# A change to a kernel

A Trainium2 kernel in raw Bass. Each change is traced through the code before it is run; then its result is given, and at the end why.

## The inputs

The reference program's inputs, by name, type and shape:

~~~text
x: float32 [4, 256, 256]
fside_BxS2xS2_0: float32 [4, 256, 256]
ctx_1024: float32 [4, 256, 128]
mask_BxS2_bf1: bool [4, 256]
L0_ffn_w1: float32 [704, 256]
L0_ffn_w2: float32 [704, 256]
L0_ffn_w3: float32 [256, 704]
L1_xattn_Wq: float32 [256, 2048]
L1_xattn_Wk: float32 [128, 1024]
L1_xattn_Wv: float32 [128, 1024]
L1_xattn_Wo: float32 [2048, 256]
L1_ffn_router_weight: float32 [8, 256]
L1_ffn_sh_gate: float32 [1024, 256]
L1_ffn_sh_up: float32 [1024, 256]
L1_ffn_sh_down: float32 [256, 1024]
L1_ffn_r_gate: float32 [128, 256]
L1_ffn_r_up: float32 [128, 256]
L1_ffn_r_down: float32 [256, 128]
~~~

## The kernel

This version passes the check below. Parts that the changes do not touch are left out, as marked.

~~~python
from contextlib import ExitStack
import concourse.bass as bass
from concourse import mybir
F32 = mybir.dt.float32
F32R = mybir.dt.float32r
BF16 = mybir.dt.bfloat16
U8 = mybir.dt.uint8
ALU = mybir.AluOpType
ACT = mybir.ActivationFunctionType
AX = mybir.AxisListType
P = 128
NB, T, D = 4, 256, 256
NT, ND = T // P, D // P
I = 128
H, DH = 16, 128
PAIRS = H // 2
BIT = 704
BIT_FULL = BIT // P
BIT_REST = BIT - BIT_FULL * P
BIT_CHUNKS = BIT_FULL + 1
INTER, ROUTED = 1024, 128
FFN = INTER + ROUTED
FFN_CHUNKS = FFN // P
NR = 8
LN_EPS, Q_EPS, BIT_EPS = 1e-5, 1e-6, 1e-8
QMAX = 127.0
MAGIC = 1.5 * 2.0 ** 23
MASKED = 1e30
SCALE = float(DH) ** -0.5
LINKS = 30
ATT_UNITS = 2 * PAIRS
WQ_LOADS = 4
FFN_UNITS = 6
def build(nc, x_in, gu_in, guT_in, ctx_in, ctxT_in, mask_in, w12T_in, w3T_in, wqT_in, wkT_in,
          wvT_in, wo_in, routerT_in, gateT_in, upT_in, downT_in, out):
    with ExitStack() as ctx:
        def sb(name, shape, dt=F32, stack=ctx):
            return stack.enter_context(nc.sbuf_tensor(name, shape, dt))
        def sem(name):
            return ctx.enter_context(nc.semaphore(name))
        bank = {n: ctx.enter_context(nc.psum_tensor("bank_" + n, [P, 512], F32))
                for n in ("qa", "s0", "s1", "pt", "u", "o", "x0", "x1")}
        CHUNK_BANKS = (bank["s0"], bank["s1"], bank["pt"])
        NEXT_BANKS = (bank["x1"], bank["u"], bank["pt"])
        PREP_BANKS = (bank["qa"], bank["o"])
# ... lines 46 to 62 left out
        RAW, HI, LO = (gate_raw, up_raw, down_raw), (gate_hi, up_hi, down_hi), (gate_lo, up_lo, down_lo)
# ... lines 64 to 79 left out
        xn = sb("xn", [P, NT, D])
        xt_hi = sb("xt_hi", [P, ND, T], F32R)
        xt_lo = sb("xt_lo", [P, ND, T], F32R)
# ... lines 83 to 135 left out
        S = {}
# ... lines 137 to 155 left out
        def f32(ap):
            return ap.bitcast(F32)
        def ffn_unit(u, tensors):
            which, half = u // 2, u % 2
            t = tensors[which]
            if which < 2:
                return t[:, half, :]
            n = FFN_CHUNKS * D // 2
            return t[:, :, :].rearrange("p c d -> p (c d)")[:, half * n:(half + 1) * n]
# ... lines 165 to 167 left out
            def expert_weights(b):
                if not (isinstance(b, int) and b == 0):
                    sp.wait_ge(S["q_rounded"], 2 * b)
                    sp.wait_ge(S["ctx_lo"], b)
                sp.dma_start(gu[:, :, :], gu_in[b].rearrange("(o p) d -> p o d", p=P)).then_inc(S["gu_in"], 16)
                sp.dma_start(cx[:, :, :], ctx_in[b].rearrange("(o p) d -> p o d", p=P)).then_inc(S["cx_in"], 16)
                sp.dma_start(cxT[:, :], ctxT_in[b]).then_inc(S["cx_in"], 16)
                sp.dma_start(mask8[:, :], mask_in[b].partition_broadcast(P)).then_inc(S["mask_in"], 16)
            def turned_expert_weights(b, done):
                sp.dma_start(guT[:, b, :, :], guT_in[b].rearrange("(k p) o -> p k o", p=P)).then_inc(S[done], 16)
            def x_rows(dram, b):
                return dram[b].rearrange("(t p) d -> p t d", p=P)
            def store(b):
                sp.wait_ge(S["ffn_x"], b + 1)
                sp.dma_start(x_rows(out, b), x[:, b, :, :]).then_inc(S["out_done"], 16)
# ... lines 183 to 221 left out
        def _(pe):
            def split_mm(out_ap, w_hi, w_lo, r_hi, r_lo, start, stop):
                passes = [(w_hi, r_hi), (w_hi, r_lo), (w_lo, r_hi)]
                passes = [(w, r) for w, r in passes if w is not None and r is not None]
                for n, (w, r) in enumerate(passes):
                    last = pe.matmul(out_ap, w, r, start=start and n == 0, stop=stop and n == len(passes) - 1,
                                     skip_group_check=True)
                return last
            def turn_xn(dst):
                for t in range(NT):
                    for k in range(ND):
                        last = pe.transpose(dst[:, k * T + t * P:k * T + (t + 1) * P],
                                            xn[:, t, k * P:(k + 1) * P], ident[:, :])
                return last
            def q_turn_x0():
                pe.wait_ge(S["lnq_xn"], 1)
                turn_xn(bank["x0"]).then_inc(S["q0_xt"], 1)
            def q_turn_next():
                pe.wait_ge(S["q_wscale"], 2)
                pe.wait_ge(S["next_xn"], 1)
                for b in range(1, NB):
# ... lines 243 to 247 left out
            def q_spread(b, s):
                pe.wait_ge(S["q_diag"], 2 * b + s + 1)
                w = 512 if s == 0 else 256
                dst = bank["x0"] if s == 0 else bank["x1"]
                pe.matmul(dst[:, 0:w], ones[:, :], dg[:, 0:w // P, :].rearrange("p a c -> p (a c)"),
                          start=True, stop=True).then_inc(S["q_spread"], 1)
# ... lines 254 to 265 left out
            def q_product(b, s):
                pe.wait_ge(S["q_bf"], 2 * b + s + 1)
                if s == 0:
                    pe.wait_ge(S["q_bf_w"], b + 1)
                for t in range(NT):
                    if s == 0:
                        for k in range(ND):
                            last = pe.matmul(bank["x0"][:, t * D:(t + 1) * D], qT[:, k, t * P:(t + 1) * P],
                                             qT[:, 2 + k, :], start=(k == 0), stop=(k == ND - 1))
                    else:
                        last = pe.matmul(bank["x0"][:, t * D:(t + 1) * D], qT[:, 0, t * P:(t + 1) * P],
                                         qT[:, 1, :], start=True, stop=True)
                pe.wait_ge(S["q_wdiag"], 2 * b + s + 1)
                pe.matmul(bank["x1"][:, 0:D], ones[:, :], dg[:, 2:4, :].rearrange("p a c -> p (a c)"),
                          start=True, stop=True).then_inc(S["q_prod"], 1)
            def q_turn_act(b):
                pe.wait_ge(S["q_act"], b + 1)
                for t in range(NT):
                    last = pe.transpose(bank["x0"][:, t * P:(t + 1) * P], act1[:, t, :], ident[:, :])
                last.then_inc(S["q_xt"], 1)
            def q_piece(n, b):
                if n == 0:
                    q_spread(b, 0)
                elif n == 1:
                    q_turn_rounded(b, 0)
                elif n == 2:
                    q_product(b, 0)
                elif n == 3:
                    q_turn_act(b)
                elif n == 4:
                    q_spread(b, 1)
                elif n == 5:
                    q_turn_rounded(b, 1)
                elif n == 6:
                    q_product(b, 1)
            def bit_up(b, c):
                if c >= 3:
                    pe.wait_ge(S["bit_prod"], BIT_CHUNKS * b + c - 2)
                dst = CHUNK_BANKS[c % 3]
                if c < BIT_FULL:
                    sides = ((0, c * P), (T, BIT + BIT_REST + c * P))
                else:
                    sides = ((0, BIT_FULL * P),)
                first = True
                for at, col in sides:
                    for k in range(ND):
                        w = w12[:, k, col:col + P]
                        last = split_mm(dst[:, at:at + T], w, None, xt_hi[:, k, :], xt_lo[:, k, :], first, k == ND - 1)
                        first = False
                last.then_inc(S["bit_mm"], 1)
            def bit_down(b, c):
                if c == 0:
                    pe.wait_ge(S["w3_ready"], 2)
                pe.wait_ge(S["bit_hi"], BIT_CHUNKS * b + c + 1)
                pe.wait_ge(S["bit_lo"], BIT_CHUNKS * b + c + 1)
                rows = P if c < BIT_FULL else BIT_REST
                for t in range(NT):
                    for half in (act_hi, act_lo):
                        last = pe.matmul(bank["u"][:, t * D:(t + 1) * D], half[0:rows, c % 3, t * P:(t + 1) * P],
                                         w3[0:rows, c, :], start=(c == 0 and t == 0 and half is act_hi),
                                         stop=(c == BIT_CHUNKS - 1), skip_group_check=True)
                last.then_inc(S["bit_y"], 1)
            def bit_turn(b):
                pe.wait_ge(S["lnb_xn"], b + 1)
                turn_xn(bank["x0"]).then_inc(S["lnb_t"], 1)
            def bit_layer(b, between=None):
                pe.wait_ge(S["lnb_hi"], b + 1)
                pe.wait_ge(S["lnb_lo"], b + 1)
                for c in range(BIT_CHUNKS + 2):
                    if c < BIT_CHUNKS:
                        bit_up(b, c)
                    if c >= 2:
                        bit_down(b, c - 2)
                    if between is not None:
                        between(c)
            def att_turn(b):
                pe.wait_ge(S["lna_xn"], b + 1)
                turn_xn(bank["x0"]).then_inc(S["lna_t"], 1)
            def queries(b, h):
                p = h // 2
                if h % 2 == 0 and p >= 1:
                    pe.wait_ge(S["qa_l"], PAIRS * b + p)
                dst = bank["qa"][:, (h % 2) * T:(h % 2 + 1) * T]
                for k in range(ND):
                    last = split_mm(dst, a_hi[:, h, k, :], a_lo[:, h, k, :], xt_hi[:, k, :], xt_lo[:, k, :],
                                    k == 0, k == ND - 1)
                if h % 2 == 1:
                    last.then_inc(S["qa_mm"], 1)
            def scores(b, h):
                pe.wait_ge(S["qa_l"], PAIRS * b + h // 2 + 1)
                if h >= 2:
                    pe.wait_ge(S["s_min"], H * b + h - 1)
                dst = bank["s0"] if h % 2 == 0 else bank["s1"]
                ring, col = (h // 2) % 2, (h % 2) * T
                for t in range(NT):
                    cols = slice(col + t * P, col + (t + 1) * P)
                    last = split_mm(dst[:, t * T:(t + 1) * T], qa_hi[:, ring, cols], qa_lo[:, ring, cols],
                                    cxT_hi[:, :], cxT_lo[:, :], True, True)
                last.then_inc(S["s_mm"], 1)
            def turn_probs(b, h):
                pe.wait_ge(S["s_norm"], H * b + h + 1)
                if h >= 1:
                    pe.wait_ge(S["t_l"], H * b + h)
                for t in range(NT):
                    for s in range(2):
# ... lines 371 to 373 left out
            def mix(b, h):
                pe.wait_ge(S["t_l"], H * b + h + 1)
                if h >= 1:
                    pe.wait_ge(S["u_l"], H * b + h)
                for s in range(2):
                    last = split_mm(bank["u"][:, 0:T], cx_hi[:, s, :], cx_lo[:, s, :], pt_hi[:, s, :],
                                    pt_lo[:, s, :], s == 0, s == 1)
                last.then_inc(S["u_mm"], 1)
            def project(b, h):
                pe.wait_ge(S["u_l"], H * b + h + 1)
                for t in range(NT):
                    cols = slice(t * P, (t + 1) * P)
                    last = split_mm(bank["o"][:, t * D:(t + 1) * D], ut_hi[:, cols], ut_lo[:, cols],
                                    c_hi[:, h, :], c_lo[:, h, :], h == 0 and t == 0, h == H - 1)
                last.then_inc(S["o_mm"], 1)
            def attention(b, beside=None):
                for h in range(H):
                    turn_probs(b, h)
                    if h + 4 < H:
                        queries(b, h + 4)
                    if h + 2 < H:
                        scores(b, h + 2)
                    if beside is not None:
                        beside(h)
                    if h >= 1:
                        project(b, h - 1)
                    mix(b, h)
            def ffn_turn(b):
                pe.wait_ge(S["lnf_xn"], b + 1)
                turn_xn(bank["x0"]).then_inc(S["lnf_t"], 1)
            def route(b):
                pe.wait_ge(S["router_hi"], 1)
                pe.wait_ge(S["router_lo"], 1)
                pe.wait_ge(S["lnf_hi"], b + 1)
                pe.wait_ge(S["lnf_lo"], b + 1)
                for t in range(NT):
                    for k in range(ND):
# ... lines 411 to 437 left out
            def ffn_layer(b, last):
                route(b)
                pe.wait_ge(S["ffn_w_lo_pool"], FFN_UNITS // 2)
                pe.wait_ge(S["ffn_w_lo_dve"], FFN_UNITS // 2)
                for c in range(FFN_CHUNKS + 2):
                    if c < FFN_CHUNKS:
                        ffn_up(b, c)
                    if not last and c == FFN_CHUNKS:
                        pe.wait_ge(S["ffn_prod"], FFN_CHUNKS * b + FFN_CHUNKS - 2)
                        pe.wait_ge(S["ctx_lo"], b + 2)
                        scores(b + 1, 0)
                    if not last and c == FFN_CHUNKS + 1:
                        pe.wait_ge(S["ffn_prod"], FFN_CHUNKS * b + FFN_CHUNKS - 1)
                        scores(b + 1, 1)
                    if c == 2 and not last:
                        pe.wait_ge(S["bit_x"], b + 2)
                    if c >= 2:
                        ffn_down(b, c - 2)
                    if not last and c == 2:
                        att_turn(b + 1)
                    if not last and c in (5, 6):
                        if c == 5:
                            pe.wait_ge(S["lna_hi"], b + 2)
                            pe.wait_ge(S["lna_lo"], b + 2)
                        queries(b + 1, 2 * (c - 5))
                        queries(b + 1, 2 * (c - 5) + 1)
            Q_STEPS = {1: 0, 4: 1, 5: 2, 8: 3, 10: 4, 12: 5, 13: 6}
            def batch(b, last):
                def beside(h):
                    if h in Q_STEPS:
                        q_piece(Q_STEPS[h], b + 1)
                attention(b, None if last else beside)
                if not last:
                    bit_turn(b + 1)
                project(b, H - 1)
                if not last:
                    bit_layer(b + 1, lambda c: ffn_turn(b) if c == 3 else None)
                else:
                    ffn_turn(b)
                ffn_layer(b, last)
            def prep_unit(k):
                p = k // 2
                pe.wait_ge(S[("wq", "wo")[k % 2] + str(p * WQ_LOADS // PAIRS)], 16)
                if k < 2:
                    pe.wait_ge(S[("wk_in", "wv_in")[k]], 16)
                if k >= 2:
# ... lines 484 to 519 left out
            def beside_bit(c):
                if c < 3:
                    prep_unit(11 + c)
                if c == 1:
                    pe.wait_ge(S["next_read"], 1)
# ... lines 525 to 540 left out
        def _(act):
            def split_hi(dst, src, done, scale=1.0):
                act.activation(dst, src, ACT.Copy, scale=scale).then_inc(done, 1)
            def ln_hi(b, kind, dst):
                act.wait_ge(S[kind + "_t"], b + 1)
                split_hi(dst[:, :, :].rearrange("p k t -> p (k t)"), bank["x0"][:, :], S[kind + "_hi"])
            def q_tanh(b):
                act.wait_ge(S["q_hs"], b + 1)
                act.activation(qw[:, 0:NT, 0:I], hs[:, :, 0:I], ACT.Tanh, scale=0.5).then_inc(S["q_tanh"], 1)
            def q_round(b, s):
                act.wait_ge(S["q_scales"], 2 * b + s + 1)
                w = D if s == 0 else I
                for j in range(4):
                    last = act.activation(qw[:, j, 0:w], qw[:, j, 0:w], ACT.Copy, scale=qrecip[:, j:j + 1], bias=MAGIC)
                last.then_inc(S["q_rounded"], 1)
            def q_bf(b, s):
                act.wait_ge(S["q_turned"], 2 * b + s + 1)
                act.activation(qT[:, 0:2, :].rearrange("p a n -> p (a n)"), bank["x0"][:, :], ACT.Copy,
                               bias=-MAGIC).then_inc(S["q_bf"], 1)
            def q_wscale(b, s):
                act.wait_ge(S["q_prod"], 2 * b + s + 1)
                act.copy(wscale[:, :], bank["x1"][:, 0:D]).then_inc(S["q_wscale"], 1)
            def ctx_split_hi(b):
                act.wait_ge(S["cx_in"], 32 * (b + 1))
                act.copy(cx_hi[:, :, :], cx[:, :, :])
                act.copy(cxT_hi[:, :], cxT[:, :]).then_inc(S["ctx_hi"], 1)
            def queries_hi(b, p):
                act.wait_ge(S["qa_mm"], PAIRS * b + p + 1)
                split_hi(qa_hi[:, p % 2, :], bank["qa"][:, :], S["qa_h"])
            def exps(b, h):
                act.wait_ge(S["s_min"], H * b + h + 1)
                for t in range(NT):
                    row = prob[:, h % 2, t, :]
                    last = act.activation(row, row, ACT.Exp, scale=-1.0, bias=row_min[:, h % 2, t:t + 1],
                                          accum_out=row_sum[:, h % 2, t:t + 1])
                last.then_inc(S["s_exp"], 1)
            def probs_hi(b, h):
                act.wait_ge(S["t_mm"], H * b + h + 1)
                split_hi(pt_hi[:, :, :].rearrange("p s t -> p (s t)"), bank["pt"][:, :], S["t_h"])
            def mix_hi(b, h):
                act.wait_ge(S["u_mm"], H * b + h + 1)
                split_hi(ut_hi[:, :], bank["u"][:, 0:T], S["u_h"])
            def attention(b, last):
                for h in range(H):
                    if h >= 1:
                        mix_hi(b, h - 1)
                    probs_hi(b, h)
                    if h % 2 == 1 and h + 3 < H:
                        queries_hi(b, (h + 3) // 2)
                    if h + 2 < H:
                        exps(b, h + 2)
                    if last:
                        continue
                    if h == 3:
                        q_round(b + 1, 0)
                    if h == 4:
                        q_bf(b + 1, 0)
                    if h == 5:
                        q_wscale(b + 1, 0)
                    if h == 6:
                        q_tanh(b + 1)
                    if h == 11:
                        q_round(b + 1, 1)
                    if h == 12:
                        q_bf(b + 1, 1)
                    if h == 13:
                        q_wscale(b + 1, 1)
            def bit_sig(b, c):
                act.wait_ge(S["bit_mm"], BIT_CHUNKS * b + c + 1)
                src = CHUNK_BANKS[c % 3]
                if c < BIT_FULL:
                    act.activation(sig[:, c % 3, :], src[:, 0:T], ACT.Sigmoid).then_inc(S["bit_sig"], 1)
                else:
                    act.activation(sig[BIT_REST:P, c % 3, :], src[0:BIT_REST, 0:T], ACT.Sigmoid
                                   ).then_inc(S["bit_sig"], 1)
            def bit_high(b, c):
                act.wait_ge(S["bit_prod"], BIT_CHUNKS * b + c + 1)
                rows = P if c < BIT_FULL else BIT_REST
                act.copy(act_hi[0:rows, c % 3, :], act_raw[0:rows, c % 3, :]).then_inc(S["bit_hi"], 1)
            def ffn_high(b, c):
                act.wait_ge(S["ffn_prod"], FFN_CHUNKS * b + c + 1)
                act.copy(act_hi[:, c % 3, :], act_raw[:, c % 3, :]).then_inc(S["ffn_hi"], 1)
            def ffn_sig(b, c):
                act.wait_ge(S["ffn_mm"], FFN_CHUNKS * b + c + 1)
                act.activation(sig[:, c % 3, :], CHUNK_BANKS[c % 3][:, 0:T], ACT.Sigmoid).then_inc(S["ffn_sig"], 1)
            def batch(b, last):
                attention(b, last)
                if not last:
                    ln_hi(b + 1, "lnb", xt_hi)
                mix_hi(b, H - 1)
                if not last:
                    for c in range(4):
                        bit_sig(b + 1, c)
                        bit_high(b + 1, c)
                        if c == 1:
                            ctx_split_hi(b + 1)
                ln_hi(b, "lnf", yt_hi)
                if not last:
                    for c in range(4, BIT_CHUNKS):
                        bit_sig(b + 1, c)
                        bit_high(b + 1, c)
                for c in range(FFN_CHUNKS):
                    ffn_sig(b, c)
                    ffn_high(b, c)
                    if c == 1:
                        act.wait_ge(S["route_d"], b + 1)
                        act.activation(top_w[:, :, :], top_d[:, :, :], ACT.Sigmoid).then_inc(S["route_sig"], 1)
                    if not last:
                        if c == 3:
                            ln_hi(b + 1, "lna", xt_hi)
                        if c == 5:
                            queries_hi(b + 1, 0)
                        if c == 6:
                            queries_hi(b + 1, 1)
                if not last:
                    exps(b + 1, 0)
                    exps(b + 1, 1)
            def prep_hi(k):
                act.wait_ge(S["prep_mm"], k + 1)
                dst = (a_hi[:, 2 * (k // 2):2 * (k // 2) + 2, :, :].rearrange("p h s c -> p (h s c)") if k % 2 == 0 else
                       c_hi[:, 2 * (k // 2):2 * (k // 2) + 2, :].rearrange("p h d -> p (h d)"))
                split_hi(dst, PREP_BANKS[k % 2][:, :], S["prep_hi"], scale=-SCALE if k % 2 == 0 else 1.0)
            def ffn_weights_hi(u):
                act.wait_ge(S[f"ffn_w{u}"], 16)
                act.copy(ffn_unit(u, HI), ffn_unit(u, RAW)
                         ).then_inc(S["ffn_w_hi"], 1)
            def magnitudes(w, raw, k):
                act.activation(w, raw, ACT.Abs, accum_out=gsum[0:w.shape[0], k:k + 1]).then_inc(S["abs_done"], 1)
# ... lines 669 to 729 left out
        def _(pool):
            def power(b, kind):
                pool.wait_ge(S[kind + "_ve"], b + 1)
                pool.tensor_tensor(ln_rstd[:, :], ln_ve[:, :], half_exp[:, 1, 0, :], ALU.pow
                                   ).then_inc(S[kind + "_pow"], 1)
            def q_roots(b0, b1):
                for sign in range(2):
                    last = pool.tensor_tensor(root0[:, sign, b0:b1, :], ratio0[:, sign, b0:b1, :],
                                              half_exp[:, sign, b0:b1, :], ALU.pow)
                last.then_inc(S["q_roots"], 1)
            def lnq_power(b0, b1):
                pool.wait_ge(S["lnq_ve"], 1 if b0 == 0 else 2)
                pool.tensor_tensor(lnq_rstd[:, b0:b1, :], lnq_rstd[:, b0:b1, :], half_exp[:, 1, b0:b1, :], ALU.pow
                                   ).then_inc(S["lnq_pow"], 1)
            def q_spread_diagonals(b, s):
                if s == 0:
                    pool.wait_ge(S["q_sis"], b + 1)
                    columns = [sis[:, i, k:k + 1] for i in range(2) for k in range(ND)]
                else:
                    pool.wait_ge(S["q_ratio"], b + 1)
                    pool.tensor_tensor(sis[:, :, 0], ratio1[:, :], half_exp[:, :, 0, 0], ALU.pow
                                       ).then_inc(S["q_root"], 1)
                    pool.wait_ge(S["q_root"], b + 1)
                    columns = [sis[:, i, 0:1] for i in range(2)]
                pool.nop(nofuse=True)
                for j, column in enumerate(columns):
                    last = pool.tensor_scalar(dg[:, j, :], ident[:, :], column, 1.0, ALU.mult, ALU.mult)
                last.then_inc(S["q_diag"], 1)
            def q_scale_diagonals(b, s):
                pool.wait_ge(S["q_scales"], 2 * b + s + 1)
                pool.nop(nofuse=True)
                for j in (2, 3):
                    last = pool.tensor_scalar(dg[:, j, :], ident[:, :], qscale[:, s, j:j + 1], 1.0, ALU.mult, ALU.mult)
                last.then_inc(S["q_wdiag"], 1)
            def q_gate_up(b):
                pool.wait_ge(S["q_hs"], b + 1)
                pool.tensor_tensor(act1[:, :, :], hs[:, :, 0:I], hs[:, :, I:2 * I], ALU.mult).then_inc(S["q_gu"], 1)
            def q_act(b):
                pool.wait_ge(S["q_gu"], b + 1)
                pool.wait_ge(S["q_sigm"], b + 1)
                pool.tensor_tensor(act1[:, :, :], act1[:, :, :], qw[:, 0:NT, 0:I], ALU.mult).then_inc(S["q_act"], 1)
            def normalise(b, h):
                pool.wait_ge(S["s_inv"], H * b + h + 1)
                pool.nop(nofuse=True)
                for t in range(NT):
                    row = prob[:, h % 2, t, :]
                    last = pool.tensor_scalar(row, row, row_inv[:, h % 2, t:t + 1], valid_b[:, 0:1],
                                              ALU.mult, ALU.mult)
                last.then_inc(S["s_norm"], 1)
            def bit_low(b, c):
                pool.wait_ge(S["bit_hi"], BIT_CHUNKS * b + c + 1)
                rows = P if c < BIT_FULL else BIT_REST
                pool.tensor_tensor(act_lo[0:rows, c % 3, :], act_raw[0:rows, c % 3, :],
                                   f32(act_hi[0:rows, c % 3, :]), ALU.subtract).then_inc(S["bit_lo"], 1)
            def ffn_low(b, c):
                pool.wait_ge(S["ffn_hi"], FFN_CHUNKS * b + c + 1)
                pool.tensor_tensor(act_lo[:, c % 3, :], act_raw[:, c % 3, :], f32(act_hi[:, c % 3, :]),
                                   ALU.subtract).then_inc(S["ffn_lo"], 1)
            def batch(b, last):
                for h in range(H):
                    if h + 1 < H:
                        normalise(b, h + 1)
                    if last:
                        continue
                    if h == 0:
                        q_spread_diagonals(b + 1, 0)
                    if h == 3:
                        q_scale_diagonals(b + 1, 0)
                    if h == 6:
                        q_gate_up(b + 1)
                    if h == 7:
                        q_act(b + 1)
                    if h == 9:
                        q_spread_diagonals(b + 1, 1)
                    if h == 11:
                        q_scale_diagonals(b + 1, 1)
                    if h == 14:
                        power(b + 1, "lnb")
                power(b, "lnf")
                if not last:
                    for c in range(BIT_CHUNKS):
                        bit_low(b + 1, c)
                    power(b + 1, "lna")
                for c in range(FFN_CHUNKS):
                    ffn_low(b, c)
                if not last:
                    normalise(b + 1, 0)
            pool.memset(ones[:, :], 1.0).then_inc(S["consts"], 1)
            pool.memset(gsum[:, :], 0.0)
            pool.memset(half_exp[:, 0, :, :], 0.5)
# ... lines 820 to 845 left out
            def ffn_weights_lo(u):
                pool.wait_ge(S["ffn_w_hi"], u + 1)
                pool.tensor_tensor(ffn_unit(u, LO), ffn_unit(u, RAW), f32(ffn_unit(u, HI)), ALU.subtract
                                   ).then_inc(S["ffn_w_lo_pool"], 1)
# ... lines 850 to 861 left out
        def _(dve):
            links = {"base": 0, "n": 0}
            def link(ins):
                links["n"] += 1
                ins.then_inc(S["dve_self"], 1)
                dve.wait_ge(S["dve_self"], links["base"] + links["n"])
            def hold():
                dve.nop(nofuse=True)
            def ln_stats_of(b, kind):
                hold()
                for t in range(NT):
                    last = dve.bn_stats(ln_stats[:, t, :], x[:, b, t, :])
                link(last)
                hold()
                for t in range(NT):
                    last = dve.bn_aggr(ln_mv[:, t, :], ln_stats[:, t, :])
                link(last)
                dve.tensor_scalar(ln_ve[:, :], ln_mv[:, :, 1], LN_EPS, None, ALU.add).then_inc(S[kind + "_ve"], 1)
            def ln_apply(b, kind):
                dve.wait_ge(S[kind + "_pow"], b + 1)
                for t in range(NT):
                    last = dve.tensor_scalar(xn[:, t, :], x[:, b, t, :], ln_mv[:, t, 0:1], ln_rstd[:, t:t + 1],
                                             ALU.subtract, ALU.mult)
                last.then_inc(S[kind + "_xn"], 1)
            def ln_lo(b, kind, hi, lo):
                dve.wait_ge(S[kind + "_hi"], b + 1)
                dve.tensor_tensor(lo[:, :, :].rearrange("p k t -> p (k t)"), bank["x0"][:, :],
                                  f32(hi[:, :, :].rearrange("p k t -> p (k t)")), ALU.subtract
                                  ).then_inc(S[kind + "_lo"], 1)
            def lnq_stats_of(batches):
# ... lines 892 to 902 left out
                dve.tensor_scalar(lnq_rstd[:, rows, :], lnq_mv[:, rows, :, 1], LN_EPS, None, ALU.add
                                  ).then_inc(S["lnq_ve"], 1)
            def lnq_apply(b, dst):
                for t in range(NT):
                    last = dve.tensor_scalar(dst[:, t, :], x[:, b, t, :], lnq_mv[:, b, t, 0:1],
                                             lnq_rstd[:, b, t:t + 1], ALU.subtract, ALU.mult)
                return last
            def q_amax0_x(b, src):
                return dve.tensor_reduce(amax0[:, 0, b, :], src[:, :].rearrange("p (k t) -> p k t", k=ND), AX.X,
                                         ALU.max, apply_absolute_value=True)
            def q_amax0_w(b):
                return dve.tensor_reduce(amax0[:, 1, b, :], guT[:, b, :, :], AX.X, ALU.max,
                                         apply_absolute_value=True)
            def q_ratio0(b0, b1):
                ax, aw = amax0[:, 0, b0:b1, :], amax0[:, 1, b0:b1, :]
                link(dve.tensor_scalar(amax0[:, :, b0:b1, :], amax0[:, :, b0:b1, :], Q_EPS, None, ALU.max))
                link(dve.reciprocal(aw, aw))
                link(dve.tensor_tensor(ax, ax, aw, ALU.mult))
                for sign in range(2):
                    last = dve.tensor_scalar(ratio0[:, sign, b0:b1, :], ax, Q_EPS * Q_EPS, None, ALU.max)
                last.then_inc(S["q_ratio0"], 1)
            def q_take(b):
                if isinstance(b, int):
                    dve.wait_ge(S["q_roots"], 1)
                dve.tensor_copy(sis[:, :, :], root0[:, :, b, :]).then_inc(S["q_sis"], 1)
            def q_ratio1(b):
                dve.wait_ge(S["q_xt"], b + 1)
                link(dve.tensor_reduce(amax1[:, 0:1], bank["x0"][:, 0:T], AX.X, ALU.max, apply_absolute_value=True))
                link(dve.tensor_scalar(amax1[:, :], amax1[:, :], Q_EPS, None, ALU.max))
                link(dve.reciprocal(amax1[:, 1:2], amax1[:, 1:2]))
                link(dve.tensor_tensor(amax1[:, 0:1], amax1[:, 0:1], amax1[:, 1:2], ALU.mult))
                for sign in range(2):
                    last = dve.tensor_scalar(ratio1[:, sign:sign + 1], amax1[:, 0:1], Q_EPS * Q_EPS, None, ALU.max)
                last.then_inc(S["q_ratio"], 1)
            def q_ctx_amax(b):
                dve.wait_ge(S["cx_in"], 32 * (b + 1))
                dve.tensor_reduce(amax1[:, 1:2], cxT[:, :], AX.X, ALU.max, apply_absolute_value=True)
            def q_scaled_w(b, s):
                if s == 0:
                    dve.wait_ge(S["gu_in"], 16 * (b + 1))
                dve.wait_ge(S["q_spread"], 2 * b + s + 1)
                w = D if s == 0 else I
                s_row = (bank["x0"] if s == 0 else bank["x1"])[:, 0:w]
                for j in range(2):
                    dve.tensor_tensor(qw[:, 2 + j, 0:w], gu[:, j, :] if s == 0 else cx[:, j, :], s_row, ALU.mult)
            def q_scaled_x(b, s):
                w = D if s == 0 else I
                inv_row = (bank["x0"] if s == 0 else bank["x1"])[:, w:2 * w]
                for j in range(2):
                    last = dve.tensor_tensor(qw[:, j, 0:w], xn[:, j, :] if s == 0 else act1[:, j, :], inv_row, ALU.mult)
                link(last)
            def q_scales(b, s):
                w = D if s == 0 else I
                link(dve.tensor_reduce(rowmax[:, :], qw[:, :, 0:w], AX.X, ALU.max, apply_absolute_value=True))
                link(dve.tensor_scalar(qscale[:, s, :], rowmax[:, :], Q_EPS, 1.0 / QMAX, ALU.max, ALU.mult))
                dve.reciprocal(qrecip[:, :], qscale[:, s, :]).then_inc(S["q_scales"], 1)
            def q_bf_w(b):
                dve.wait_ge(S["q_turned"], 2 * b + 1)
                dve.tensor_scalar(qT[:, 2:4, :].rearrange("p a n -> p (a n)"), bank["x1"][:, :], -MAGIC, None, ALU.add
                                  ).then_inc(S["q_bf_w"], 1)
            def q_dequant(b, s):
                dve.wait_ge(S["q_wscale"], 2 * b + s + 1)
                for t in range(NT):
                    last = dve.scalar_tensor_tensor(out=hs[:, t, :], in0=bank["x0"][:, t * D:(t + 1) * D],
                                                    scalar=qscale[:, s, t:t + 1], in1=wscale[:, :],
                                                    op0=ALU.mult, op1=ALU.mult)
                return last
            def q_sigmoid(b):
                dve.wait_ge(S["q_tanh"], b + 1)
                e = qw[:, 0:NT, 0:I]
                dve.tensor_scalar(e, e, 0.5, 0.5, ALU.mult, ALU.add).then_inc(S["q_sigm"], 1)
            def q_residual(b):
                link(q_dequant(b, 1))
                link(dve.tensor_tensor(x[:, b, :, :], x[:, b, :, :], hs[:, :, :], ALU.add))
            def bit_act(b, c):
                n = BIT_CHUNKS * b + c + 1
                dve.wait_ge(S["bit_sig"], n)
                src, r = CHUNK_BANKS[c % 3], c % 3
                if c < BIT_FULL:
                    rows = P
                    last = dve.tensor_tensor(act_raw[:, r, :], sig[:, r, :], src[:, T:2 * T], ALU.mult)
                else:
                    rows = BIT_REST
                    last = dve.tensor_tensor(act_raw[0:rows, r, :], sig[rows:P, r, :], src[rows:P, 0:T], ALU.mult)
                last.then_inc(S["bit_prod"], 1)
            def add_bank(b, which, done):
                dve.tensor_tensor(x[:, b, :, :].rearrange("p t d -> p (t d)"), bank[which][:, :],
                                  x[:, b, :, :].rearrange("p t d -> p (t d)"), ALU.add).then_inc(S[done], 1)
            def bit_residual(b):
                dve.wait_ge(S["bit_y"], BIT_CHUNKS * (b + 1))
                add_bank(b, "u", "bit_x")
                dve.wait_ge(S["bit_x"], b + 1)
            def ctx_split_lo(b):
                dve.wait_ge(S["ctx_hi"], b + 1)
                dve.tensor_tensor(cx_lo[:, :, :], cx[:, :, :], f32(cx_hi[:, :, :]), ALU.subtract)
                dve.tensor_tensor(cxT_lo[:, :], cxT[:, :], f32(cxT_hi[:, :]), ALU.subtract).then_inc(S["ctx_lo"], 1)
            def mask_row(b):
                dve.wait_ge(S["mask_in"], 16 * (b + 1))
                dve.tensor_reduce(valid_b[:, :], mask8[:, :], AX.X, ALU.max)
                dve.tensor_scalar(masked[:, :], mask8[:, :], -MASKED, MASKED, ALU.mult, ALU.add
                                  ).then_inc(S["mask_row"], 1)
            def queries_lo(b, p):
                dve.wait_ge(S["qa_h"], PAIRS * b + p + 1)
                dve.tensor_tensor(qa_lo[:, p % 2, :], bank["qa"][:, :], f32(qa_hi[:, p % 2, :]), ALU.subtract
                                  ).then_inc(S["qa_l"], 1)
            def row_minima(b, h):
# ... lines 1009 to 1013 left out
                for t in range(NT):
                    last = dve.tensor_tensor_reduce(out=prob[:, h % 2, t, :], in0=src[:, t * T:(t + 1) * T],
                                                    in1=masked[:, :], scale=1.0, scalar=3.0e38, op0=ALU.add,
                                                    op1=ALU.min, accum_out=row_min[:, h % 2, t:t + 1])
                last.then_inc(S["s_min"], 1)
            def row_inverses(b, h):
                dve.wait_ge(S["s_exp"], H * b + h + 1)
                dve.reciprocal(row_inv[:, h % 2, :], row_sum[:, h % 2, :]).then_inc(S["s_inv"], 1)
            def probs_lo(b, h):
                dve.wait_ge(S["t_h"], H * b + h + 1)
                dve.tensor_tensor(pt_lo[:, :, :].rearrange("p s t -> p (s t)"), bank["pt"][:, :],
                                  f32(pt_hi[:, :, :].rearrange("p s t -> p (s t)")), ALU.subtract
                                  ).then_inc(S["t_l"], 1)
            def mix_lo(b, h):
                dve.wait_ge(S["u_h"], H * b + h + 1)
                dve.tensor_tensor(ut_lo[:, :], bank["u"][:, 0:T], f32(ut_hi[:, :]), ALU.subtract
                                  ).then_inc(S["u_l"], 1)
            def attention(b, beside):
                for h in range(H):
                    if h >= 1:
                        mix_lo(b, h - 1)
                    if h + 1 < H:
                        row_inverses(b, h + 1)
                    probs_lo(b, h)
                    if h + 2 < H:
                        row_minima(b, h + 2)
                    if h % 2 == 1 and h + 3 < H:
                        queries_lo(b, (h + 3) // 2)
                    beside(h)
            def ffn_act(b, c):
                n = FFN_CHUNKS * b + c + 1
                dve.wait_ge(S["ffn_sig"], n)
                src, r = CHUNK_BANKS[c % 3], c % 3
                link(dve.tensor_tensor(sig[:, r, :], sig[:, r, :], src[:, 0:T], ALU.mult))
                dve.tensor_tensor(act_raw[:, r, :], sig[:, r, :], src[:, T:2 * T], ALU.mult
                                  ).then_inc(S["ffn_prod"], 1)
# ... lines 1050 to 1058 left out
            def route_sum(b):
                dve.wait_ge(S["route_sig"], b + 1)
                link(dve.tensor_tensor(comb[:, :], top_w[:, :, 0], top_w[:, :, 1], ALU.add))
            def ffn_residual(b):
                dve.wait_ge(S["ffn_y"], FFN_CHUNKS * (b + 1))
                for t in range(NT):
                    last = dve.scalar_tensor_tensor(out=x[:, b, t, :], in0=bank["o"][:, t * D:(t + 1) * D],
                                                    scalar=comb[:, t:t + 1], in1=x[:, b, t, :],
                                                    op0=ALU.mult, op1=ALU.add)
                link(last)
                add_bank(b, "u", "ffn_x")
            def batch(b, last):
                nxt = b + 1
                def beside(h):
                    if last:
                        return
                    if h == 0:
                        q_take(nxt)
                        lnq_apply(nxt, xn)
                    elif h == 1:
                        q_scaled_w(nxt, 0)
                    elif h == 2:
                        q_scaled_x(nxt, 0)
                        q_scales(nxt, 0)
                    elif h == 3:
                        q_ctx_amax(nxt)
                    elif h == 4:
                        q_bf_w(nxt)
                    elif h == 6:
                        q_dequant(nxt, 0).then_inc(S["q_hs"], 1)
                    elif h == 7:
                        q_sigmoid(nxt)
                    elif h == 8:
                        q_ratio1(nxt)
                    elif h == 10:
                        q_scaled_w(nxt, 1)
                        q_scaled_x(nxt, 1)
                        q_scales(nxt, 1)
                    elif h == 13:
                        q_residual(nxt)
                    elif h == 14:
                        ln_stats_of(nxt, "lnb")
                    elif h == 15:
                        ln_apply(nxt, "lnb")
                attention(b, beside)
                if not last:
                    ln_lo(nxt, "lnb", xt_hi, xt_lo)
                mix_lo(b, H - 1)
                dve.wait_ge(S["o_mm"], H * (b + 1))
                add_bank(b, "o", "att_x")
                dve.wait_ge(S["att_x"], b + 1)
                ln_stats_of(b, "lnf")
                if not last:
                    bit_act(nxt, 0)
                ln_apply(b, "lnf")
                if not last:
                    bit_act(nxt, 1)
                    bit_act(nxt, 2)
                    mask_row(nxt)
                    bit_act(nxt, 3)
                    ctx_split_lo(nxt)
                    bit_act(nxt, 4)
                ln_lo(b, "lnf", yt_hi, yt_lo)
                if not last:
                    bit_act(nxt, 5)
                    bit_residual(nxt)
                    ln_stats_of(nxt, "lna")
# ... lines 1126 to 1153 left out
            def ternary_scales():
                dve.wait_ge(S["gamma_mm"], 1)
                link(dve.tensor_scalar(gam[:, :], bank["u"][:, 0:4], 1.0 / (BIT * D), None, ALU.mult))
                link(dve.tensor_tensor(gam[:, 2:3], gam[:, 2:3], gam[:, 3:4], ALU.add))
                link(dve.tensor_scalar(gam[:, 0:3], gam[:, 0:3], BIT_EPS, None, ALU.add))
                link(dve.reciprocal(gam[:, 0:3], gam[:, 0:3]))
            def ternary(part):
                lo, hi = MAGIC - 1.0, MAGIC + 1.0
                if part == 0:
# ... lines 1163 to 1177 left out
            dve.wait_ge(S["lnq_pow"], 1)
            lnq_apply(0, xn).then_inc(S["lnq_xn"], 1)
            dve.wait_ge(S["guT0_in"], 16)
            q_amax0_w(0)
# ... lines 1182 to 1195 left out
            lnq_stats_of(range(1, NB))
            q_dequant(0, 0).then_inc(S["q_hs"], 1)
            q_sigmoid(0)
            q_ratio1(0)
# ... lines 1200 to 1221 left out
            def ffn_weights_lo(u):
                dve.wait_ge(S["ffn_w_hi"], u + 1)
                dve.tensor_tensor(ffn_unit(u, LO), ffn_unit(u, RAW), f32(ffn_unit(u, HI)), ALU.subtract
                                  ).then_inc(S["ffn_w_lo_dve"], 1)
# ... lines 1226 to 1261 left out
def kernel(**inputs):
# ... lines 1263 to 1265 left out
    def t(a):
        return np.ascontiguousarray(np.swapaxes(np.asarray(a), -1, -2))
# ... lines 1268 to 1290 left out
    for name, a in layout.items():
        a = np.ascontiguousarray(a)
        arrays[f"in_{name}"] = a
        args.append(nc.dram_tensor(f"in_{name}", a.shape, mybir.dt.from_np(a.dtype), kind="ExternalInput").ap())
    args.append(nc.dram_tensor("out_x", (NB, T, D), F32, kind="ExternalOutput").ap())
# ... lines 1296 to 1298 left out
~~~

## The check

Each version is built for the chip and then run in the instruction-level simulator with its race detector on. The run must end, and the outputs must be finite and agree with the reference within bounds. A version can fail by a data race, a semaphore race, a deadlock, NaN or inf, wrong values, a read of memory that it has not written, or a refusal by the build. The simulator fills memory that was never written with NaN and refuses most reads of bytes that still belong to an earlier tile.

## Change 1, to the kernel above

~~~diff
--- before.py
+++ after.py
@@ -299,6 +299,9 @@
                 elif n == 6:
                     q_product(b, 1)
             def bit_up(b, c):
+                if c == 0:
+                    pe.wait_ge(S["lnb_hi"], b + 1)
+                    pe.wait_ge(S["lnb_lo"], b + 1)
                 if c >= 3:
                     pe.wait_ge(S["bit_prod"], BIT_CHUNKS * b + c - 2)
                 dst = CHUNK_BANKS[c % 3]
@@ -328,10 +331,8 @@
             def bit_turn(b):
                 pe.wait_ge(S["lnb_xn"], b + 1)
                 turn_xn(bank["x0"]).then_inc(S["lnb_t"], 1)
-            def bit_layer(b, between=None):
-                pe.wait_ge(S["lnb_hi"], b + 1)
-                pe.wait_ge(S["lnb_lo"], b + 1)
-                for c in range(BIT_CHUNKS + 2):
+            def bit_layer(b, between=None, begun=0):
+                for c in range(begun, BIT_CHUNKS + 2):
                     if c < BIT_CHUNKS:
                         bit_up(b, c)
                     if c >= 2:
@@ -394,10 +395,12 @@
                     if h + 2 < H:
                         scores(b, h + 2)
                     if beside is not None:
-                        beside(h)
+                        beside(h, 0)
                     if h >= 1:
                         project(b, h - 1)
                     mix(b, h)
+                    if beside is not None:
+                        beside(h, 1)
             def ffn_turn(b):
                 pe.wait_ge(S["lnf_xn"], b + 1)
                 turn_xn(bank["x0"]).then_inc(S["lnf_t"], 1)
@@ -461,17 +464,25 @@
                             pe.wait_ge(S["lna_lo"], b + 2)
                         queries(b + 1, 2 * (c - 5))
                         queries(b + 1, 2 * (c - 5) + 1)
-            Q_STEPS = {1: 0, 4: 1, 5: 2, 8: 3, 10: 4, 12: 5, 13: 6}
+            Q_STEPS = {(0, 1): 0, (4, 0): 1, (4, 1): 2, (6, 1): 3, (8, 1): 4, (10, 1): 5, (11, 0): 6}
             def batch(b, last):
-                def beside(h):
-                    if h in Q_STEPS:
-                        q_piece(Q_STEPS[h], b + 1)
+                def beside(h, part):
+                    if (h, part) in Q_STEPS:
+                        q_piece(Q_STEPS[h, part], b + 1)
+                    if (h, part) == (13, 0):
+                        bit_turn(b + 1)
+                    if h >= H - 2 and part == 0:
+                        pe.wait_ge(S["s_min"], H * b + h + 1)
+                        bit_up(b + 1, h - (H - 2))
                 attention(b, None if last else beside)
                 if not last:
-                    bit_turn(b + 1)
+                    pe.wait_ge(S["t_l"], H * (b + 1))
+                    bit_up(b + 1, 2)
                 project(b, H - 1)
                 if not last:
-                    bit_layer(b + 1, lambda c: ffn_turn(b) if c == 3 else None)
+                    pe.wait_ge(S["u_l"], H * (b + 1))
+                    bit_down(b + 1, 0)
+                    bit_layer(b + 1, lambda c: ffn_turn(b) if c == 3 else None, begun=3)
                 else:
                     ffn_turn(b)
                 ffn_layer(b, last)
@@ -587,24 +598,28 @@
                     probs_hi(b, h)
                     if h % 2 == 1 and h + 3 < H:
                         queries_hi(b, (h + 3) // 2)
+                    if not last:
+                        if h == 4:
+                            q_bf(b + 1, 0)
+                        if h == 5:
+                            q_wscale(b + 1, 0)
+                        if h == 10:
+                            q_round(b + 1, 1)
+                        if h == 11:
+                            q_bf(b + 1, 1)
+                            q_wscale(b + 1, 1)
                     if h + 2 < H:
                         exps(b, h + 2)
-                    if last:
-                        continue
-                    if h == 3:
-                        q_round(b + 1, 0)
-                    if h == 4:
-                        q_bf(b + 1, 0)
-                    if h == 5:
-                        q_wscale(b + 1, 0)
-                    if h == 6:
-                        q_tanh(b + 1)
-                    if h == 11:
-                        q_round(b + 1, 1)
-                    if h == 12:
-                        q_bf(b + 1, 1)
-                    if h == 13:
-                        q_wscale(b + 1, 1)
+                    if not last:
+                        if h == 3:
+                            q_round(b + 1, 0)
+                        if h == 5:
+                            q_tanh(b + 1)
+                        if h == 13:
+                            ln_hi(b + 1, "lnb", xt_hi)
+                        if h == 14:
+                            bit_sig(b + 1, 0)
+                            bit_high(b + 1, 0)
             def bit_sig(b, c):
                 act.wait_ge(S["bit_mm"], BIT_CHUNKS * b + c + 1)
                 src = CHUNK_BANKS[c % 3]
@@ -626,13 +641,14 @@
             def batch(b, last):
                 attention(b, last)
                 if not last:
-                    ln_hi(b + 1, "lnb", xt_hi)
+                    bit_sig(b + 1, 1)
                 mix_hi(b, H - 1)
                 if not last:
-                    for c in range(4):
+                    bit_high(b + 1, 1)
+                    for c in range(2, 4):
                         bit_sig(b + 1, c)
                         bit_high(b + 1, c)
-                        if c == 1:
+                        if c == 2:
                             ctx_split_hi(b + 1)
                 ln_hi(b, "lnf", yt_hi)
                 if not last:
@@ -787,27 +803,31 @@
                                    ALU.subtract).then_inc(S["ffn_lo"], 1)
             def batch(b, last):
                 for h in range(H):
+                    if not last and h == 0:
+                        q_spread_diagonals(b + 1, 0)
                     if h + 1 < H:
                         normalise(b, h + 1)
                     if last:
                         continue
-                    if h == 0:
-                        q_spread_diagonals(b + 1, 0)
                     if h == 3:
                         q_scale_diagonals(b + 1, 0)
+                    if h == 5:
+                        q_gate_up(b + 1)
                     if h == 6:
-                        q_gate_up(b + 1)
-                    if h == 7:
                         q_act(b + 1)
-                    if h == 9:
+                    if h == 8:
                         q_spread_diagonals(b + 1, 1)
-                    if h == 11:
+                    if h == 10:
                         q_scale_diagonals(b + 1, 1)
+                    if h == 12:
+                        power(b + 1, "lnb")
                     if h == 14:
-                        power(b + 1, "lnb")
+                        bit_low(b + 1, 0)
+                if not last:
+                    bit_low(b + 1, 1)
                 power(b, "lnf")
                 if not last:
-                    for c in range(BIT_CHUNKS):
+                    for c in range(2, BIT_CHUNKS):
                         bit_low(b + 1, c)
                     power(b + 1, "lna")
                 for c in range(FFN_CHUNKS):
@@ -1028,8 +1048,9 @@
                 dve.wait_ge(S["u_h"], H * b + h + 1)
                 dve.tensor_tensor(ut_lo[:, :], bank["u"][:, 0:T], f32(ut_hi[:, :]), ALU.subtract
                                   ).then_inc(S["u_l"], 1)
-            def attention(b, beside):
+            def attention(b, before, beside):
                 for h in range(H):
+                    before(h)
                     if h >= 1:
                         mix_lo(b, h - 1)
                     if h + 1 < H:
@@ -1073,47 +1094,53 @@
                     if last:
                         return
                     if h == 0:
-                        q_take(nxt)
                         lnq_apply(nxt, xn)
                     elif h == 1:
                         q_scaled_w(nxt, 0)
+                        q_scaled_x(nxt, 0)
                     elif h == 2:
-                        q_scaled_x(nxt, 0)
                         q_scales(nxt, 0)
                     elif h == 3:
                         q_ctx_amax(nxt)
                     elif h == 4:
                         q_bf_w(nxt)
+                    elif h == 5:
+                        q_dequant(nxt, 0).then_inc(S["q_hs"], 1)
                     elif h == 6:
-                        q_dequant(nxt, 0).then_inc(S["q_hs"], 1)
+                        q_sigmoid(nxt)
                     elif h == 7:
-                        q_sigmoid(nxt)
-                    elif h == 8:
                         q_ratio1(nxt)
-                    elif h == 10:
+                    elif h == 9:
                         q_scaled_w(nxt, 1)
                         q_scaled_x(nxt, 1)
                         q_scales(nxt, 1)
+                    elif h == 11:
+                        q_residual(nxt)
+                    elif h == 12:
+                        ln_stats_of(nxt, "lnb")
                     elif h == 13:
-                        q_residual(nxt)
-                    elif h == 14:
-                        ln_stats_of(nxt, "lnb")
+                        ln_lo(nxt, "lnb", xt_hi, xt_lo)
                     elif h == 15:
+                        bit_act(nxt, 0)
+                def before(h):
+                    if last:
+                        return
+                    if h == 0:
+                        q_take(nxt)
+                    elif h == 13:
                         ln_apply(nxt, "lnb")
-                attention(b, beside)
-                if not last:
-                    ln_lo(nxt, "lnb", xt_hi, xt_lo)
+                attention(b, before, beside)
                 mix_lo(b, H - 1)
+                if not last:
+                    bit_act(nxt, 1)
                 dve.wait_ge(S["o_mm"], H * (b + 1))
                 add_bank(b, "o", "att_x")
                 dve.wait_ge(S["att_x"], b + 1)
                 ln_stats_of(b, "lnf")
                 if not last:
-                    bit_act(nxt, 0)
+                    bit_act(nxt, 2)
                 ln_apply(b, "lnf")
                 if not last:
-                    bit_act(nxt, 1)
-                    bit_act(nxt, 2)
                     mask_row(nxt)
                     bit_act(nxt, 3)
                     ctx_split_lo(nxt)
~~~

### Trace

**Step 1. Hunks in order.**
1. PE `bit_up`: the `lnb_hi`/`lnb_lo` waits move here, at c == 0; reads `xt_hi`, `xt_lo`.
2. PE `bit_layer`: loses those waits and gains `begun`.
3. PE `attention`: `beside(h, 0)` before `project`, `beside(h, 1)` after `mix`.
4. PE `Q_STEPS` and `batch`: q pieces come earlier; `bit_turn` at (13,0) into x0; `bit_up` 0 and 1 at (14,0) and (15,0) into s0 and s1; `bit_up` 2 into pt after `t_l`; `bit_down` 0 into u after `u_l`; the loop then starts at 3.
5. ACT `attention`: `q_bf`, `q_wscale`, `q_round` move, some ahead of `exps`; `q_tanh` at 5; `ln_hi` at 13; `bit_sig`/`bit_high` of chunk 0 at 14.
6. ACT `batch`: `bit_sig` 1, `mix_hi` 15, `bit_high` 1, then chunks 2 and 3; `ctx_split_hi` after chunk 2.
7. Pool `batch`: diagonals, gate, act and power come earlier; `bit_low` 0 at h 14, `bit_low` 1 before `power(b, "lnf")`.
8. DVE `attention`: `before(h)` added.
9. DVE `batch`: q work earlier; `ln_apply` in `before(13)`; `ln_lo` in `beside(13)`; `bit_act` 0 in `beside(15)`; `bit_act` 1 after `mix_lo` 15; `bit_act` 2 after the lnf statistics.

**Step 2. Constants.** BIT = 704 gives BIT_FULL = 5 and BIT_CHUNKS = 6. H = 16. Take b = 0, next batch 1. Batch 0's own bit layer accounts for `bit_prod` = 6, `bit_hi` = 6 and `bit_mm` = 6. Chunk 0 of batch 1 needs 7 of each.

**Step 3. First q piece.** Pool now runs `q_spread_diagonals(1, 0)` ahead of `normalise(0, 1)`, waiting on `q_sis` >= 2. Does DVE reach `q_take(1)` without that normalise? `before(0)` precedes every wait of DVE's h 0, so yes. PE's `q_spread` at (0,1) waits `q_diag` >= 3, which Pool then supplies. Whether `root0` for batches 1 to 3 is complete by `before(0)` rests on omitted prologue lines; `q_take` itself waits only for `q_roots` >= 1. This remains unsettled.

**Step 4. Middle trips, h 3 to 5.** ACT h 3 ends with `q_round(1, 0)`, fed by DVE's `q_scales` at h 2. PE (4,0) turns the rounded values; `q_turn_rounded` is left out, but its increment `q_turned` feeds ACT's `q_bf` at h 4 and DVE's `q_bf_w` at h 4. PE (4,1) waits for both, and for `q_wdiag` from Pool h 3. ACT h 5 runs `q_wscale` before `exps(7)`; `q_prod` was issued at PE (4,1). DVE `beside(5)` dequantises and ACT's `q_tanh` follows `exps(7)`; `s_min` for head 7 comes from DVE's `row_minima` earlier in h 5. No cycle here. x0 and x1 are rewritten by `q_product` only after `q_bf` and `q_bf_w`, the two reads.

**Step 5. h 6 to 11.** Pool `q_act` at 6 feeds PE (6,1), then `q_ratio1` at DVE 7, Pool diagonals at 8, PE (8,1), DVE 9, and ACT `q_round(1, 1)` at 10. PE (10,1) feeds ACT `q_bf` at 11, then PE (11,0), then `q_wscale` at ACT 11. PE (11,0) precedes `project(10)` and `mix(11)`. Does ACT need either of those before `q_bf`? ACT h 11 begins with `mix_hi(0, 10)`, which needs mix 10, issued at PE h 10. That closes this suspicion.

**Step 6. h 12 and 13.** Pool `power(1, "lnb")` at 12 follows the DVE statistics of 12. DVE `before(13)` applies them, PE (13,0) turns into x0, ACT h 13 splits after `exps(15)`, and DVE `beside(13)` waits `lnb_hi` >= 2. `scores(0, 15)` is issued ahead of `bit_turn` in PE h 13, so `row_minima` 15 and `exps(15)` can run. Is `xt_hi` still needed by queries? The last is `queries(0, 15)` at PE h 11, ahead of the turn. The Trainium skill's TensorE page says that matmuls start and complete in program order, so `lnb_t` covers that read.

**Step 7. PE h 14.** `turn_probs(0, 14)` has `s_norm` from Pool h 13. (14,0) waits `s_min` >= 15, given by DVE h 12, then `lnb_hi` and `lnb_lo` >= 2, both from h 13. `bit_up(1, 0)` writes s0, whose last reader was `row_minima` 14, and raises `bit_mm` to 7. `project(13)` and `mix(14)` follow, so `u_mm` reaches 15. PE does not block here.

**Step 8. ACT h 14.** Order: `mix_hi(0, 13)` raises `u_h` to 14; then `probs_hi(0, 14)`. `exps` is skipped because 16 < 16 is false. `bit_sig(1, 0)` waits `bit_mm` >= 7, which arrives. Next is `bit_high(1, 0)`: `act.wait_ge(S["bit_prod"], BIT_CHUNKS * b + c + 1)` with b = 1, so `bit_prod` >= 7. Which instruction supplies the seventh? `last.then_inc(S["bit_prod"], 1)` in `bit_act(1, 0)`, called by DVE in `beside(15)`.

**Step 9. Does DVE reach `beside(15)`?** DVE h 14: `mix_lo(0, 13)` needs `u_h` >= 14, present; `row_inverses(15)` has `s_exp` from ACT h 13; `probs_lo(14)` has `t_h` from ACT h 14. `beside(14)` does nothing. DVE h 15: `before(15)` does nothing, then `if h >= 1: mix_lo(b, h - 1)` runs `mix_lo(0, 14)`, with `dve.wait_ge(S["u_h"], H * b + h + 1)` = 15. The only increment from 14 to 15 is `mix_hi(0, 14)`, first in ACT's h 15 and behind the `bit_high` of h 14.

So ACT waits for `bit_prod` 7 from a DVE instruction behind `mix_lo(0, 14)`, and DVE waits for `u_h` 15 from an ACT instruction behind `bit_high(1, 0)`. Could an engine pass its own wait? Each wait stands ahead of the needed instruction in its stream, and the Trainium skill's PSUM page gives ScalarE and VectorE queues as strict FIFO. The cycle is independent of timing.

**Step 10. Rest of the stall.** PE h 15 waits for `t_l` 15 in the head's turn, can issue `bit_up(1, 1)`, then its `project(14)` needs `u_l` 15 and stops. Pool stops in `bit_low(1, 0)` at `bit_hi` >= 7. Neither can add to `bit_prod` or `u_h`.

**Step 11. Remaining places.** `bit_up(1, 2)` writes pt after `t_l` >= 16, the last read of pt by `probs_lo`. `bit_down(1, 0)` starts u after `u_l` >= 16, the last read of u by `mix_lo`. Both guards fit, but execution stops earlier.

**Step 12. Weighing.** The ordering of `root0` cannot be settled from the printed lines and is only a possibility. The ACT/DVE cycle at heads 14 and 15 of batch 0 uses fully printed functions, and every schedule meets it. The forecast is a deadlock with ACT held on `bit_prod` and DVE on `u_h`.

Verdict before the run: it deadlocks (chance of passing: 3 in 100).

### Result

The version failed with a data race.

~~~text
RaceCondition: Single-core race (core 0)
READ(xn) without proper synchronization with prior op WRITE(xn) which is DVE instruction #144, but this READ is only synchronized with DVE instructions through #143.
Prior Instruction I-3408 : DVE TensorScalarPtr out=[dt.float32@xn_set:[[512, 128], [1, 256]]] in=[dt.float32@x_set:R[DVE_tmp_3413][[2048, 128], [1, 256]], dt.float32@lnq_mv_set:R[DVE_tmp_3419][[16, 128], [1, 1]], dt.float32@lnq_rstd_set:R[DVE_tmp_3421][[8, 128], [1, 1]]] op0=AluOpType.subtract reverse0=False op1=AluOpType.mult reverse1=False apply_transpose=False is_tensor_scalar_addr=False is_scalar_tensor_tensor=False is_tensor_tensor_scan=False negate_second_output=False 
Current Instruction I-3468 : DVE TensorTensor out=[dt.float32@qw_set:[[1024, 128], [1, 256]]] in=[dt.float32@xn_set:[[512, 128], [1, 256]], dt.float32@bank_x0_set+256:[[512, 128], [1, 256]]] op=AluOpType.mult 
~~~

## Trying a fix

The message names a read of `xn` synchronized through DVE #143, while the write is #144, printed as I-3408. I-3408 is the first half of `lnq_apply`; I-3468 is in `q_scaled_x`, which the change moved from head 2 to `beside(1)`. At head 1, `probs_lo(1)` proves `row_inverses(1)` and, through `exps(2)`, `row_minima(2)`; both precede `lnq_apply`. Head 2 had proved `row_inverses(2)`, which follows it. The repair can put a proven increment after the write: `lnq_apply` in `before(0)` precedes `row_inverses(1)`. A `link` would serve, but would alter a count likely tied to `LINKS`. Steps 8 and 9 name a further fault, the ACT/DVE cycle: `bit_act(nxt, 0)` must precede `mix_lo(0, 14)`, so it moves to `beside(14)`. No other printed move shows the `xn` slip.

~~~diff
--- before.py
+++ after.py
@@ -1094,7 +1094,5 @@
                     if last:
                         return
-                    if h == 0:
-                        lnq_apply(nxt, xn)
-                    elif h == 1:
+                    if h == 1:
                         q_scaled_w(nxt, 0)
                         q_scaled_x(nxt, 0)
@@ -1121,5 +1119,5 @@
                     elif h == 13:
                         ln_lo(nxt, "lnb", xt_hi, xt_lo)
-                    elif h == 15:
+                    elif h == 14:
                         bit_act(nxt, 0)
                 def before(h):
@@ -1128,4 +1126,5 @@
                     if h == 0:
                         q_take(nxt)
+                        lnq_apply(nxt, xn)
                     elif h == 13:
                         ln_apply(nxt, "lnb")
~~~

The wait of `probs_lo(1)` now covers both writes of `xn`, since `row_inverses(1)` follows them. At head 14 `bit_act` waits only for `bit_sig` 7, which ACT supplies before `bit_high`, so the cycle opens. The link count stays. The earlier `xn` write should be safe after the `lna` turn, though those calls are partly left out. Another race among the many moved pieces remains the main risk; the walk through the printed waits found none. Chance of passing: 80 in 100.

The patched version passed the check.

The run confirms the patched version under the checker; it was not run on a chip. The patch gives the `xn` write a proven completion and keeps the move of `q_scaled_x`. It gives up only having `lnq_apply` behind head 0's DVE work and `bit_act(nxt, 0)` behind head 15's. "must precede `mix_lo(0, 14)`" is false: moving `bit_high(1, 0)` behind `mix_hi(0, 14)` and `probs_hi(0, 15)` also opens the cycle. It must be behind both, because `bit_act(nxt, 0)` in `beside(15)` stands behind `mix_lo(0, 14)` and `probs_lo(0, 15)`. The hunk that moves `bit_act(nxt, 0)` was not tested alone. The safety of the earlier write leaned on left-out lines.

## Why change 1 failed

The rule comes from the message: a same-engine read needs a synchronised write, and program order on DVE does not count. Before the change, `mix_lo(0, 1)` also protected the read: it waits for `mix(0, 1)`, which waits for `probs_lo(0, 1)`, issued after the write. The Trainium skill's VectorE page measured stale reads between consecutive operations, removed by one intervening DVE operation. Several intervene here, so only the checker likely objects.

The trace in hindsight. No step followed the write of `xn` by `lnq_apply` to its read in `q_scaled_x`. Step 3 covered h 0, and step 4 began at "Middle trips, h 3 to 5", so the move of `q_scaled_x` from h 2 to h 1 was covered only by step 1's "q work earlier".

Step 12 and the verdict named the wrong first failure: the cycle sits at heads 14 and 15, while this read occurs at head 1 of the same batch. Step 3 is also inexact where it says that `q_take` waits for `q_roots` >= 1: that wait stands under `if isinstance(b, int)`, and the register-held offset of `x_set` in the message suggests that `b` is not an int there, so that it would be skipped.

The cycle of steps 8 and 9 does follow from the printed lines, though the failing run stopped before it. The patched version lacks it: `bit_act(nxt, 0)` is at h 14, ahead of `mix_lo(0, 14)`. No run showed the deadlock itself.

To carry over. When a consumer on the same engine moves closer to its producer, trace every wait now between them back to the last instruction of that engine it proves complete. If that falls before the producer, and no explicit drain stands between, the checker sees a race on DVE, whatever the program order.
